# A change to a kernel

A Trainium2 kernel in raw Bass. Each change is traced through the code before it is run; then its result is given, and at the end why.

## The inputs

From the reference program:

~~~python
kernel_name = 'mk_xattn_ffn_d1_seqx_r8_7290b5'
~~~

The reference program's inputs, by name, type and shape:

~~~text
x: float32 [64, 64, 128]
ctx_1024: float32 [64, 64, 128]
L0_xattn_ln_g: float32 [128]
L0_xattn_ln_b: float32 [128]
L0_xattn_cln_g: float32 [128]
L0_xattn_cln_b: float32 [128]
L0_xattn_Wq: float32 [128, 1024]
L0_xattn_Wkv: float32 [128, 128]
L0_xattn_Wo: float32 [1024, 128]
L0_xattn_Wff1: float32 [128, 1024]
L0_xattn_Wff2: float32 [512, 128]
L0_ffn_ln1_g: float32 [128]
L0_ffn_ln1_b: float32 [128]
L0_ffn_ln2_g: float32 [128]
L0_ffn_ln2_b: float32 [128]
L0_ffn_wq: float32 [128, 128]
L0_ffn_bq: float32 [128]
L0_ffn_wk: float32 [128, 128]
L0_ffn_bk: float32 [128]
L0_ffn_wv: float32 [128, 128]
L0_ffn_bv: float32 [128]
L0_ffn_wo: float32 [128, 128]
L0_ffn_bo: float32 [128]
L0_ffn_gate_w: float32 [128, 8]
L0_ffn_gate_b: float32 [8]
L0_ffn_w1: float32 [8, 128, 512]
L0_ffn_b1: float32 [8, 512]
L0_ffn_w2: float32 [8, 512, 128]
L0_ffn_b2: float32 [8, 128]
~~~

## The kernel

This version passes the check below. Parts that the changes do not touch are left out, as marked.

~~~python
from contextlib import ExitStack
import concourse.bass as bass
from concourse import mybir
from concourse.alu_op_type import AluOpType as ALU
F32 = mybir.dt.float32
I32 = mybir.dt.int32
ACT = mybir.ActivationFunctionType
AX_X = mybir.AxisListType.X
P = 128
SEQ = 64
PER_TILE = P // SEQ
TILES = 4
GT = TILES * P
GB = GT // SEQ
HEADS = 16
HP = HEADS // 2
D1 = 64
D2 = P // HEADS
FF = 512
FC = FF // P
EXPERTS = 8
BLOCK = 128
BA = BLOCK // P
WIDE = 128
PAIRS = 3
EPS = 1e-5
SCALE1 = float(D1) ** -0.5
SCALE2 = float(D2) ** -0.5
# ... lines 29 to 48 stand in the diff
            uses += [f"o1a{p - 1}", f"o1b{p - 1}"]
        if attn2 and p:
# ... lines 51 to 58 stand in the diff
        uses += ["X"]
    if attn2:
# ... lines 61 to 79 stand in the diff
    def full(self, name):
        bank = self.bank(name)
        return self.used[bank] + [n for n, b in self.uses if b == bank].index(name) + 1
    def item1(self, p):
        return TILES * self.g + p
    def item2(self, p):
        return TILES * (self.g - 1) + p
def wait(engine, semaphore, value):
    if isinstance(value, int) and value <= 0:
        return
    engine.wait_ge(semaphore, value)
def build(nc, x, ctx_in, wq1, wk1, wv1, wo1, wff1, wff2, wq2, wk2, wv2, wo2, vectors, bv, bo, gate_w,
# ... lines 92 to 100 left out
    with es:
# ... lines 102 to 105 left out
        def sem(name):
            return es.enter_context(nc.semaphore(name))
# ... lines 108 to 117 left out
        vec = sb("vec", [P, 10])
        bv_s = sb("bv_s", [P, P])
        bo_s = sb("bo_s", [P, P])
        gw_s = sb("gw_s", [P, WIDE])
        gb_s = sb("gb_s", [P, EXPERTS])
        ident = sb("ident", [P, P])
        head_mask = sb("head_mask", [P, HEADS])
        below = sb("below", [P, P])
        ones = sb("ones", [P, 256])
# ... lines 127 to 151 left out
        yT = sb("yT", [P, GT])
        x1 = sb("x1", [P, TILES, P])
        z = sb("z", [P, TILES, P])
        hn = sb("hn", [P, TILES, P])
        hnT = sb("hnT", [P, GT])
        q2T = sb("q2T", [P, GT])
        k2T = sb("k2T", [P, GT])
        v2block = sb("v2block", [P, GB, HP + PAIRS - 1, 2, D2 + 1])
        kspread = sb("kspread", [P, 2, PER_TILE, HEADS, SEQ])
        o2 = sb("o2", [P, TILES, P])
        o2T = q2T
        h2T = hnT
# ... lines 164 to 168 left out
        rows_out = sb("rows_out", [P, TILES, ROW])
        logits = sb("logits", [P, TILES, EXPERTS])
        chosen_wide = sb("chosen_wide", [P, WIDE])
        chosen = chosen_wide[:, 0:TILES * EXPERTS].rearrange("p (t e) -> p t e", t=TILES)
        lmax = sb("lmax", [P, TILES])
        rank_count = sb("rank_count", [P, 2, TILES, EXPERTS])
# ... lines 175 to 196 left out
        def from_buffer(buffer, at, shape):
            names = "abcd"[:len(buffer.shape) - 1]
            flat = buffer[:].rearrange(f"p {' '.join(names)} -> p ({' '.join(names)})")
            if len(shape) == 1:
                return flat[:, at:at + shape[0]]
            return flat[:, at:at + shape[0] * shape[1]].rearrange("p (a b) -> p a b", a=shape[0])
        expert_w = [from_buffer(buffer, i * EN, [EN]) for buffer in (oT, kspread) for i in range(SLOTS // 2)]
        block_rows = [from_buffer(qT, i * BA * ROW, [BA, ROW]) for i in range(SLOTS)]
        y_rows = [from_buffer(qT, SLOTS * BA * ROW + i * BLOCK, [BA, P]) for i in range(SLOTS)]
        blockT = [from_buffer(kspread, SLOTS // 2 * EN + i * BLOCK, [BLOCK]) for i in range(2)]
        mid = [from_buffer(ffT, i * FC * BLOCK, [FC, BLOCK]) for i in range(2)]
        score1 = ps("score1", [P, HEADS, SEQ])
# ... lines 209 to 214 stand in the diff
        filled = sem("filled")
        const_step = sem("const_step")
        const_ready = sem("const_ready")
        half_w = sem("half_w")
        var_ready = sem("var_ready")
        rstd_ready = sem("rstd_ready")
        next_var_ready = sem("next_var_ready")
        next_rstd_ready = sem("next_rstd_ready")
        next_shift_ready = sem("next_shift_ready")
        x_once = sem("x_once")
        next_rows = sem("next_rows")
        dve_done = sem("dve_done")
        bank_full = [sem(f"bank_full{i}") for i in range(2)]
        bank_free = [sem(f"bank_free{i}") for i in range(2)]
        score1_full = sem("score1_full")
        score1_free = sem("score1_free")
# ... lines 231 to 235 left out
        exp2_done = sem("exp2_done")
        tr_full = sem("tr_full")
        tr_free = sem("tr_free")
        tanh_done = sem("tanh_done")
# ... lines 240 to 246 stand in the diff
        scattered = sem("scattered")
        experts_in = sem("experts_in")
        block_in = [sem(f"block_in{i}") for i in range(SLOTS)]
        block_turned = sem("block_turned")
# ... lines 251 to 258 left out
        FIRST = dict(attn1=True, attn2=False, prepare=True, route=False)
        SECOND = dict(attn1=True, attn2=True, prepare=True, route=False)
        MID = dict(attn1=True, attn2=True, prepare=True, route=True)
        LAST = dict(attn1=True, attn2=True, prepare=False, route=True)
# ... lines 263 to 269 stand in the diff
            return Step(1, before=lambda b: 1 + in_bank(FIRST, b), **SECOND)
        def at_middle(g, b):
            return 1 + in_bank(FIRST, b) + in_bank(SECOND, b) + (g - 2) * in_bank(MID, b)
        def middle_step(g):
# ... lines 274 to 281 left out
        def wait_read(engine, s, name):
            engine.wait_ge(bank_free[s.bank(name)], s.full(name))
# ... lines 284 to 299 left out
        for kind, (a1, a2) in (("first", (True, False)), ("mid", (True, True)), ("drain", (False, True))):
# ... lines 301 to 311 left out
        def mid_bank(slot, c):
            at = c // 2 * GT + c % 2 * BLOCK
# ... lines 314 to 328 left out
        def put_filling(engine, some):
            engine.wait_ge(filling_at_ready, 1)
            for e in some:
                at = engine.value_load(filling_at[0:1, e:e + 1], min_val=0, max_val=idle_at - BLOCK)
# ... lines 333 to 335 left out
        def _(sp):
# ... lines 337 to 340 left out
            sp.dma_start(vec[:], vectors).then_inc(weights_in, 16)
# ... lines 342 to 348 left out
            for to, of in ((wq2_s, wq2), (wk2_s, wk2), (wv2_s, wv2), (wo2_s, wo2)):
                sp.dma_start(to[:], of).then_inc(weights_in, 16)
            sp.wait_ge(const_ready, 1)
            sp.dma_start(gw_s[:, 0:EXPERTS], gate_w).then_inc(weights_in, 16)
            for to, of in ((bv_s, bv), (bo_s, bo), (gb_s, gate_b)):
                sp.dma_start(to[:], of.partition_broadcast(P)).then_inc(weights_in, 16)
# ... lines 355 to 359 left out
            sp.wait_ge(next_rows, 2 * groups)
            sp.dma_start(expert_all[:, 0:apart, :], experts[0:apart].rearrange("e p n -> p e n")).then_inc(
                experts_in, 16)
            def load_block(s, slot, nth):
                wait(sp, y_ready, s - SLOTS + 1)
                at = sp.value_load(block_at_i[0:1, bass.ds(s, 1)], min_val=0, max_val=idle_at)
# ... lines 366 to 375 left out
        def _(pool):
            steps = [0]
            def step(ins):
                steps[0] += 1
                ins.then_inc(const_step, 1)
                pool.wait_ge(const_step, steps[0])
# ... lines 382 to 413 left out
            def spread(s, p):
                for b in range(PER_TILE):
                    at = (PER_TILE * p + b) * SEQ
                    ins = nc.gpsimd.tensor_tensor(
# ... lines 418 to 420 left out
            def normalise(prob, inv, inv_ready, count, ready):
                pool.wait_ge(inv_ready, count + 1)
                nc.gpsimd.tensor_tensor(prob[:], prob[:], inv[:, :, None].to_broadcast([P, HEADS, SEQ]),
                                        ALU.mult).then_inc(ready, 1)
            def inverse_root(which, n, ready, count, done):
                pool.wait_ge(ready, count)
                nc.gpsimd.tensor_tensor(rstd[which][:, 0:n], var[which][:, 0:n], minus_half[:, 0:n],
                                        ALU.pow).then_inc(done, 1)
            for turn, n in ((1, 2 * TILES), (2, TILES)):
                inverse_root("next", n, next_var_ready, turn, next_rstd_ready)
            def scatter(s):
                for t in range(TILES):
                    nc.gpsimd.indirect_dma_start(
                        out=sorted_in, out_offset=bass.IndirectOffsetOnAxis(ap=position_i[:, t:t + 1], axis=0),
                        in_=rows_out[:, t, :], in_offset=None).then_inc(scattered, 16)
            def body(s):
                if not (s.attn1 or s.attn2):
                    pool.wait_ge(positions_ready, groups)
                    scatter(s)
                    return
                if s.attn2:
                    for turn in (1, 2):
                        inverse_root("rows", TILES, var_ready, 3 * (s.g - 1) + turn, rstd_ready)
# ... lines 444 to 462 stand in the diff
            def block_out(s, slot, nth):
                pool.wait_ge(block_in[slot], 16 * nth)
                pool.wait_ge(expert_w_ready, s + 1)
                wait(pool, y_ready, s)
                rest = block_rows[slot][:, :, RT:RT + P]
                nc.gpsimd.tensor_tensor(rest, rest, expert_w[slot][:, None, EB2:EB2 + P].to_broadcast([P, BA, P]),
                                        ALU.add).then_inc(rest_ready, 1)
# ... lines 470 to 481 left out
        def _(act):
            def take(s, name):
                act.wait_ge(bank_full[s.bank(name)], s.full(name))
                return shared[s.bank(name)]
            def affine(to, bank, gain, bias):
                return nc.scalar.activation(to[:], bank[:], ACT.Identity, bias=vec[:, bias:bias + 1],
                                            scale=vec[:, gain:gain + 1])
            def free(s, name, ins):
                ins.then_inc(bank_free[s.bank(name)], 1)
            def copy_out(which, to, s, p):
                act.wait_ge(tr_full, tr_index(s, which, p) + 1)
                nc.scalar.copy(to[:, 0:HP // 2, :], transposed[:, 0:HP // 2, :])
                nc.scalar.copy(to[:, HP // 2:, :], transposed[:, HP // 2:, :]).then_inc(tr_free, 1)
            def out1(s, p):
                for b in range(PER_TILE):
                    bank = take(s, f"o1{'ab'[b]}{p}")
                    at = p * P + b * SEQ
                    free(s, f"o1{'ab'[b]}{p}",
                         nc.scalar.copy(oT[:, :, at:at + SEQ], bank[:].rearrange("p (h i) -> p h i", h=HP)))
            def normed(src, dst, at):
                for t in range(TILES):
                    last = nc.scalar.activation(dst[:, t, :], src[:, t, :], ACT.Identity,
                                                bias=shift_n["next"][:, at + t:at + t + 1],
                                                scale=rstd["next"][:, at + t:at + t + 1])
                return last
            def next_once(g):
                act.wait_ge(next_shift_ready, 2 * g + 1)
                normed(group_rows(x_s, g), xh, 0).then_inc(x_once, 1)
            def next_context(g):
                normed(group_rows(c_s, g), ch, TILES).then_inc(next_rows, 1)
            def next_twice(g):
                act.wait_ge(next_shift_ready, 2 * g + 2)
                normed(xh, xh, 0).then_inc(next_rows, 1)
# ... lines 515 to 519 left out
            for b, (to, gain, bias) in enumerate(((xnT, LN_G, LN_B), (cnT, CLN_G, CLN_B))):
                act.wait_ge(bank_full[b], 1)
                affine(to, shared[b], gain, bias).then_inc(bank_free[b], 1)
            act.wait_ge(rows_in, 32)
            def tanh(s, p):
                if p:
                    wait_read(act, s, f"fh{p - 1}")
# ... lines 527 to 535 stand in the diff
                    nc.scalar.copy(kblock[0:SEQ, :, 0, :], bank[0:SEQ])
                    free(s, "K", nc.scalar.copy(kblock[SEQ:P, :, 1, :], bank[SEQ:P]))
                    bank = take(s, "V")[:].rearrange("p (b j) -> p b j", b=GB)
                    nc.scalar.copy(vblock[0:SEQ, :, 0, :], bank[0:SEQ])
                    free(s, "V", nc.scalar.copy(vblock[SEQ:P, :, 1, :], bank[SEQ:P]))
                if not (s.attn1 or s.attn2):
                    route_in(s)
                    return
                if s.route and not s.attn1:
# ... lines 545 to 565 stand in the diff
                    if s.attn2 and p:
                        copy_out("2", pT2, s, p - 1)
                    if s.attn1 and p:
                        out1(s, p - 1)
# ... lines 570 to 574 left out
                    if s.prepare and p == 1:
                        next_once(s.g + 1)
                    if s.prepare and p == 2:
# ... lines 578 to 580 left out
                if s.attn1:
                    out1(s, TILES - 1)
                if s.prepare:
                    next_twice(s.g + 1)
# ... lines 585 to 591 stand in the diff
                    free(s, "G", affine(h2T, take(s, "G"), LN2_G, LN2_B))
                if s.prepare:
                    free(s, "C", affine(cnT, take(s, "C"), CLN_G, CLN_B))
            run_pipeline(act, body)
            put_filling(act, range(1, EXPERTS, 2))
            def expert_weights(s, slot):
                wait(act, y_ready, s - SLOTS + 1)
                e = act.value_load(block_expert_i[0:1, bass.ds(s, 1)], min_val=0, max_val=EXPERTS - 1)
                nc.scalar.copy(expert_w[slot], expert_all[:, bass.ds(e, 1), :].rearrange("p e n -> p (e n)")).then_inc(
                    expert_w_ready, 1)
            def turned_in(s, slot):
                act.wait_ge(block_turned, s + 1)
                nc.scalar.activation(blockT[slot % 2], turned_bank(slot), ACT.Identity,
                                     bias=vec[:, LN2_B:LN2_B + 1], scale=vec[:, LN2_G:LN2_G + 1]).then_inc(block_T, 1)
# ... lines 606 to 617 left out
        def _(dve):
            count = {"base": 0, "n": 0}
            def step(ins):
                count["n"] += 1
                ins.then_inc(dve_done, 1)
                dve.wait_ge(dve_done, count["base"] + count["n"])
            def statistics(which, tiles_of_rows, ready, count):
                for t, rows in enumerate(tiles_of_rows):
                    last = nc.vector.bn_stats(stat[which][:, t, :], rows)
                step(last)
                nc.vector.memset(carrier[:], 0.0)
                for t in range(len(tiles_of_rows)):
                    last = nc.vector.bn_aggr(mv[which][:, t, :], stat[which][:, t, :])
                step(last)
                n = len(tiles_of_rows)
                nc.vector.tensor_scalar(var[which][:, 0:n], mv[which][:, 0:n, 1], EPS, None, ALU.add).then_inc(ready, 1)
                dve.wait_ge(ready, count)
            def tiles_in(rows):
# ... lines 636 to 641 stand in the diff
                                                   rstd["rows"][:, t:t + 1], ALU.subtract, ALU.mult)
                return last
            def next_shift(n, count):
                dve.wait_ge(next_rstd_ready, count)
                nc.vector.scalar_tensor_tensor(out=shift_n["next"][:, 0:n], in0=mv["next"][:, 0:n, 0], scalar=-1.0,
                                               in1=rstd["next"][:, 0:n], op0=ALU.mult,
                                               op1=ALU.mult).then_inc(next_shift_ready, 1)
                dve.wait_ge(next_shift_ready, count)
            def next_first(g):
                statistics("next", tiles_in(group_rows(x_s, g)) + tiles_in(group_rows(c_s, g)), next_var_ready,
                           2 * g + 1)
            def next_second(g):
                dve.wait_ge(x_once, g + 1)
                dve.wait_ge(next_rows, 2 * g + 1)
                statistics("next", tiles_in(xh), next_var_ready, 2 * g + 2)
            def less_max(score, mx, prob, free_sem):
                step(nc.vector.reduce_max(mx[:], score[:], AX_X))
                nc.vector.tensor_tensor(prob[:], score[:], mx[:, :, None].to_broadcast([P, HEADS, SEQ]),
                                        ALU.subtract).then_inc(free_sem, 1)
            def invert_sum(prob, sm, inv, ready):
                step(nc.vector.reduce_sum(sm[:], prob[:], AX_X))
                nc.vector.reciprocal(inv[:], sm[:]).then_inc(ready, 1)
            dve.wait_ge(rows0_in, 32)
            next_first(0)
            next_shift(2 * TILES, 1)
            next_second(0)
# ... lines 668 to 672 left out
            def values2_in(s):
                for half, name in enumerate(("v2a", "v2b")):
                    dve.wait_ge(bank_full[s.bank(name)], s.full(name))
                    bank = shared[s.bank(name)][:].rearrange("p (b h c d) -> p b h c d", b=GB // 2, h=HP, c=2)
                    bias = bv_s[:].rearrange("p (h c d) -> p h c d", h=HP, c=2)
                    to = v2block[:, half * GB // 2:(half + 1) * GB // 2, 0:HP, :, 0:D2]
                    for c in range(2):
                        rows = slice(c * SEQ, (c + 1) * SEQ)
                        for b in range(GB // 2):
                            last = nc.vector.tensor_tensor(to[rows, b, :, c, :], bank[rows, b, :, c, :],
                                                           bias[rows, :, c, :], ALU.add)
                    last.then_inc(bank_free[s.bank(name)], 1)
            def out2(s, p):
                dve.wait_ge(bank_full[s.bank(f"o2{p}")], s.full(f"o2{p}"))
# ... lines 687 to 689 left out
                to = o2[:, p, :].rearrange("p (h c d) -> p h c d", h=HP, c=2)
                for b in range(PER_TILE):
                    rows = slice(b * SEQ, (b + 1) * SEQ)
                    last = nc.vector.reciprocal(inv[rows], bank[rows, :, b, :, D2])
                step(last)
                for b in range(PER_TILE):
                    rows = slice(b * SEQ, (b + 1) * SEQ)
                    last = nc.vector.tensor_tensor(to[rows], bank[rows, :, b, :, 0:D2],
                                                   inv[rows][:, :, :, None].to_broadcast([SEQ, HP, 2, D2]), ALU.mult)
                last.then_inc(bank_free[s.bank(f"o2{p}")], 1)
            def gated(s, p):
                dve.wait_ge(tanh_done, s.item1(p) + 1)
                fg, fh = s.bank(f"fg{p}"), s.bank(f"fh{p}")
                ins = nc.vector.scalar_tensor_tensor(out=tanh_g[:], in0=tanh_g[:], scalar=1.0,
                                                     in1=shared[fg][:], op0=ALU.add, op1=ALU.mult)
                ins.then_inc(bank_free[fg], 1)
                wait_read(dve, s, f"fg{p}")
# ... lines 707 to 713 stand in the diff
                step(nc.vector.tensor_tensor(chosen, chosen, first_wins[:, None, :].to_broadcast([P, TILES, EXPERTS]),
                                             ALU.mult))
# ... lines 716 to 722 stand in the diff
                step(nc.vector.tensor_tensor(spots[:], next_at[:, 0:TILES], rank_count[:, 0], ALU.add))
                step(nc.vector.tensor_tensor(spots[:], spots[:], chosen, ALU.mult))
                step(nc.vector.reduce_sum(position[:], spots[:], AX_X))
                nc.vector.tensor_copy(position_i[:], position[:]).then_inc(positions_ready, 1)
# ... lines 727 to 732 stand in the diff
                    g = s.g - 1
                    dve.wait_ge(bank_full[s.bank("Y")], s.full("Y"))
                    ins = nc.vector.tensor_tensor(x1[:], group_rows(x_s, g),
                                                  shared[s.bank("Y")][:].rearrange("p (t d) -> p t d", t=TILES),
# ... lines 737 to 774 stand in the diff
                    dve.wait_ge(bank_full[s.bank("P")], s.full("P"))
                    ins = nc.vector.tensor_tensor(z[:], z[:], shared[s.bank("P")][:].rearrange(
                        "p (t d) -> p t d", t=TILES), ALU.add)
                    ins.then_inc(bank_free[s.bank("P")], 1)
                    wait_read(dve, s, "P")
                    wait(dve, scattered, 16 * TILES * (s.g - 1))
                    norm(z, rows_out[:, :, RN:RN + P], 3 * g + 3).then_inc(h2_ready, 1)
# ... lines 782 to 794 stand in the diff
            per_middle = MIDDLE_VECTOR_STEPS
            with dve.Fori(2, groups - 1) as g:
                count["base"], count["n"] = (g - 2) * per_middle + first_end, 0
                body(middle_step(g))
                assert count["n"] == per_middle, f"MIDDLE_VECTOR_STEPS is {count['n']}"
            count["base"], count["n"] = 0, first_end + (groups - 3) * per_middle
# ... lines 801 to 804 left out
            step(nc.vector.tensor_tensor(rows_of[:], next_at[:, 0], room_at[:], ALU.subtract))
            step(nc.vector.tensor_tensor(compare[:], starts[:, None, :].to_broadcast([P, EXPERTS, blocks]),
                                         rows_of[:, :, None].to_broadcast([P, EXPERTS, blocks]), ALU.is_lt))
            step(nc.vector.reduce_sum(padded[:], compare[:], AX_X))
# ... lines 809 to 821 left out
            def experts_mid(s, slot, nth):
# ... lines 823 to 827 left out
                for c in range(FC):
                    if c % 2 == 0:
                        dve.wait_ge(mid_full, 2 * s + c // 2 + 1)
                    nc.vector.tensor_scalar(mid[slot % 2][:, c, :], mid_bank(slot % 2, c), w[:, EB1 + c:EB1 + c + 1],
                                            0.0, ALU.add, ALU.max).then_inc(mid_ready, 1)
                if not (isinstance(s, int) and s == 0):
                    output(s - 1, (slot - 1) % SLOTS)
            def output(s, slot):
                dve.wait_ge(rest_ready, s + 1)
                dve.wait_ge(y_full, s + 1)
                nc.vector.tensor_tensor(y_rows[slot], y_bank(slot).rearrange("p (a d) -> p a d", a=BA),
                                        block_rows[slot][:, :, RT:RT + P], ALU.add).then_inc(y_ready, 1)
# ... lines 840 to 842 left out
        def _(pe):
            def claim(s, name):
                b = s.bank(name)
                wait(pe, bank_free[b], s.full(name) - 1)
                return shared[b]
            def done(s, name, ins):
                ins.then_inc(bank_full[s.bank(name)], 1)
# ... lines 850 to 853 left out
            def mm(to, lhsT, rhs, start=True, stop=True):
                return nc.tensor.matmul(to, lhsT, rhs, start=start, stop=stop)
# ... lines 856 to 859 left out
            def scores1(s, p):
                wait(pe, score1_free, s.item1(p))
                for h in range(HP):
                    if p == 0 and h >= HP - 2:
                        wait_read(pe, s, f"Q{h}")
                    for b in range(PER_TILE):
                        at = p * P + b * SEQ
# ... lines 867 to 869 left out
            def scores2(s, p):
                wait(pe, score2_free, s.item2(p))
                pe.wait_ge(spread_ready, s.item2(p) + 1)
                for half in range(2):
                    for b in range(PER_TILE):
                        at = p * P + b * SEQ
# ... lines 876 to 879 left out
            def turn_probs(which, s, p):
                prob, ready, item = (prob1, prob1_ready, s.item1(p)) if which == "1" else \
                    (prob2, exp2_done, s.item2(p))
                pe.wait_ge(ready, item + 1)
                wait(pe, tr_free, tr_index(s, which, p))
                for h in range(HP):
                    last = nc.tensor.transpose(transposed[:, h, :], prob[:, 2 * h:2 * h + 2, :], ident[:])
                last.then_inc(tr_full, 1)
            def values1(s, p):
                pe.wait_ge(tr_free, tr_index(s, "1", p) + 1)
                for b in range(PER_TILE):
                    name = f"o1{'ab'[b]}{p}"
                    bank = claim(s, name)
                    done(s, name, mm(bank[:], vblock[:, PER_TILE * p + b], pT1[:, :, b * SEQ:(b + 1) * SEQ]))
            def values2(s, p):
                pe.wait_ge(tr_free, tr_index(s, "2", p) + 1)
                bank = claim(s, f"o2{p}")
                own = PER_TILE * 2 * (D2 + 1)
                for h in range(HP):
                    last = mm(bank[:, h * own:(h + PAIRS) * own], pT2[:, h, :],
                              v2block[:, PER_TILE * p:PER_TILE * (p + 1), h:h + PAIRS].rearrange(
                                  "p b h c d -> p h b (c d)"))
                done(s, f"o2{p}", last)
            pe.wait_ge(const_ready, 1)
            pe.wait_ge(next_rows, 2)
            for b, rows in enumerate((xh, ch)):
                turn(shared[b], rows).then_inc(bank_full[b], 1)
            pe.wait_ge(weights_in, WEIGHTS_IN)
            pe.wait_ge(half_w, 1)
# ... lines 909 to 921 stand in the diff
                        pe.wait_ge(bank_free[b], s.used[b])
                    done(s, "K", mm(claim(s, "K")[:], wk1_s[:].rearrange("p a d -> p (a d)"), cnT[:]))
                    bank = claim(s, "V")
                    for b in range(GB):
# ... lines 926 to 942 stand in the diff
                    for half, name in enumerate(("v2a", "v2b")):
                        bank = claim(s, name)
                        for b in range(GB // 2):
                            last = rows_twice(bank[:, b * P:(b + 1) * P], hnT, half * GB // 2 + b, wv2_s[:])
                        done(s, name, last)
                for p in range(TILES):
                    if s.attn1:
                        scores1(s, p)
                    if s.attn2 and p == 0:
                        project2()
                    if s.attn1:
                        for name, at in ((f"fg{p}", FF), (f"fh{p}", 0)):
                            done(s, name, mm(claim(s, name)[:], wff1_s[:, at + p * P:at + (p + 1) * P], xnT[:]))
                    if s.attn2 and p:
                        turn_probs("2", s, p - 1)
                    if s.attn2:
                        if p == 0:
                            for name in ("v2a", "v2b"):
                                wait_read(pe, s, name)
                        scores2(s, p)
                    if s.attn1 and p:
                        values1(s, p - 1)
                    if s.attn2 and p:
# ... lines 966 to 1004 stand in the diff
                if s.attn2:
                    pe.wait_ge(h2_ready, s.g)
                    done(s, "G", turn(claim(s, "G"), rows_out[:, :, RN:RN + P]))
                if s.prepare:
# ... lines 1009 to 1018 stand in the diff
                wait(pe, block_T, s - 1)
                for a in range(BA):
                    last = nc.tensor.transpose(turned_bank(slot)[:, a * P:(a + 1) * P], block_rows[slot][:, a, RN:RN + P],
                                               ident[:])
                last.then_inc(block_turned, 1)
            def output(s, slot):
                wait(pe, y_ready, s - 1)
                w = expert_w[slot]
                for a in range(BA):
                    for c in range(FC):
                        if a == 0:
                            pe.wait_ge(mid_ready, FC * s + c + 1)
                        last = mm(y_bank(slot)[:, a * P:(a + 1) * P], mid[slot % 2][:, c, a * P:(a + 1) * P],
                                  w[:, EW2 + c * P:EW2 + (c + 1) * P], start=(c == 0), stop=(c == FC - 1))
                last.then_inc(y_full, 1)
            def one_block(s, slot, nth):
# ... lines 1035 to 1038 left out
                wait(pe, mid_ready, FC * (s - 1))
# ... lines 1040 to 1049 left out
def kernel(**inputs):
# ... lines 1051 to 1072 left out
    for name, v in laid.items():
        v = np.ascontiguousarray(v)
        arrays[f"in_{name}"] = v
        args.append(nc.dram_tensor(f"in_{name}", v.shape, mybir.dt.from_np(v.dtype), kind="ExternalInput").ap())
    args.append(nc.dram_tensor("out_x", arrays["in_x"].shape, F32, kind="ExternalOutput").ap())
# ... lines 1078 to 1080 left out
~~~

## The check

Each version is built for the chip and then run in the instruction-level simulator with its race detector on. The run must end, and the outputs must be finite and agree with the reference within bounds. A version can fail by a data race, a semaphore race, a deadlock, NaN or inf, wrong values, a read of memory that it has not written, or a refusal by the build. The simulator fills memory that was never written with NaN and refuses most reads of bytes that still belong to an earlier tile.

## Change 1, to the kernel above

~~~diff
--- before.py
+++ after.py
@@ -29,20 +29,19 @@
 LN_G, LN_B, CLN_G, CLN_B, LN1_G, LN1_B, LN2_G, LN2_B, BQ, BK = range(10)
 EW1, EW2, EB1, EB2, EN = 0, FF, FF + FC * P, FF + FC * P + FC, FF + FC * P + FC + P
 RN, RT, RI, ROW = 0, P, 2 * P, 2 * P + 1
+RANKS_AT = 4
 SLOTS = 6
-def psum_uses(attn1, attn2, prepare, route):
+def psum_uses(attn1, attn2, prepare):
     uses = []
     if attn2:
         uses += ["Y"]
     if attn1:
-        uses += ["K", "V", "Q0"]
-    if route:
-        uses += ["R"]
-    if attn1:
-        uses += [f"Q{h}" for h in range(1, HP)]
+        uses += ["K", "V"] + [f"Q{h}" for h in range(HP)]
+    if attn2:
+        uses += ["H"]
     for p in range(TILES):
         if attn2 and p == 0:
-            uses += ["H", "k2", "q2", "v2a", "v2b"]
+            uses += ["k2", "q2", "v2a", "v2b"]
         if attn1:
             uses += [f"fg{p}", f"fh{p}"]
         if attn1 and p:
@@ -51,8 +50,6 @@
             uses += [f"o2{p - 1}"]
     if attn1:
         uses += [f"o1a{TILES - 1}", f"o1b{TILES - 1}"]
-    if attn1:
-        uses += ["W"]
     if attn2:
         uses += [f"o2{TILES - 1}", "O", "P"]
     if prepare:
@@ -61,19 +58,12 @@
         uses += ["G"]
     if prepare:
         uses += ["C"]
-    if attn2:
-        uses += ["L"]
-    placed, bank = [], 0
-    for name in uses:
-        placed.append((name, bank))
-        if not (attn1 and name in (f"o2{TILES - 1}", "O", "P")):
-            bank = 1 - bank
-    return placed
-MIDDLE_VECTOR_STEPS = 41
+    return [(name, at % 2) for at, name in enumerate(uses)]
+MIDDLE_VECTOR_STEPS = 42
 class Step:
     def __init__(self, g, attn1, attn2, prepare, route, before):
         self.g, self.attn1, self.attn2, self.prepare, self.route = g, attn1, attn2, prepare, route
-        self.uses = psum_uses(attn1, attn2, prepare, route)
+        self.uses = psum_uses(attn1, attn2, prepare)
         self.used = [before(0), before(1)]
     def bank(self, name):
         return dict(self.uses)[name]
@@ -209,6 +199,7 @@
         score2 = ps("score2", [P, HEADS, SEQ])
         transposed = ps("transposed", [P, HP, P])
         shared = [ps(f"shared{i}", [P, GT]) for i in range(2)]
+        side_y, side_router = (score1[:].rearrange("p h j -> p (h j)")[:, b * GT:(b + 1) * GT] for b in range(2))
         weights_in = sem("weights_in")
         rows0_in = sem("rows0_in")
         rows_in = sem("rows_in")
@@ -240,7 +231,12 @@
         hn_ready = sem("hn_ready")
         spread_ready = sem("spread_ready")
         h2_ready = sem("h2_ready")
+        y1_full = sem("y1_full")
+        y1_read = sem("y1_read")
+        logits_full = sem("logits_full")
         chosen_ready = sem("chosen_ready")
+        ranks_full = sem("ranks_full")
+        ranks_read = sem("ranks_read")
         positions_ready = sem("positions_ready")
         filling_at_ready = sem("filling_at_ready")
         blocks_ready = sem("blocks_ready")
@@ -263,7 +259,7 @@
         DRAIN = dict(attn1=False, attn2=True, prepare=False, route=True)
         ROUTE = dict(attn1=False, attn2=False, prepare=False, route=True)
         def in_bank(kind, b):
-            return sum(bank == b for _, bank in psum_uses(**kind))
+            return sum(bank == b for _, bank in psum_uses(kind["attn1"], kind["attn2"], kind["prepare"]))
         def first_step():
             return Step(0, before=lambda b: 1, **FIRST)
         def second_step():
@@ -444,19 +440,22 @@
                     wait_read(pool, s, "k2")
                     spread(s, 0)
                 for p in range(TILES):
-                    if s.prepare and p in (1, 3):
-                        inverse_root("next", 2 * TILES if p == 1 else TILES, next_var_ready,
-                                     2 * (s.g + 1) + (p + 1) // 2, next_rstd_ready)
-                    if s.route and p == TILES - 1:
-                        pool.wait_ge(positions_ready, s.g - 1)
+                    if s.prepare and p == 0:
+                        inverse_root("next", 2 * TILES, next_var_ready, 2 * (s.g + 1) + 1, next_rstd_ready)
                     if s.attn1:
                         normalise(prob1, inv1, inv1_ready, s.item1(p), prob1_ready)
-                    if s.route and p == TILES - 1:
-                        scatter(s)
                     if s.attn2 and p + 1 < TILES:
                         if p:
                             pool.wait_ge(score2_full, s.item2(p - 1) + 1)
                         spread(s, p + 1)
+                if s.prepare:
+                    if s.route:
+                        pool.wait_ge(positions_ready, s.g - 1)
+                    inverse_root("next", TILES, next_var_ready, 2 * (s.g + 1) + 2, next_rstd_ready)
+                elif s.route:
+                    pool.wait_ge(positions_ready, s.g - 1)
+                if s.route:
+                    scatter(s)
                 if s.attn2:
                     inverse_root("rows", TILES, var_ready, 3 * s.g, rstd_ready)
             run_pipeline(pool, body)
@@ -527,9 +526,9 @@
                 bank = take(s, f"fg{p}")
                 nc.scalar.activation(tanh_g[:], bank[:], ACT.Tanh, scale=0.5).then_inc(tanh_done, 1)
             def route_in(s):
-                bank = take(s, "R")[:, 0:2 * WIDE].rearrange("p (w n) -> p w n", w=2)
-                free(s, "R", nc.scalar.copy(rank_count[:].rearrange("p w t e -> p w (t e)"),
-                                            bank[:, :, 0:TILES * EXPERTS]))
+                act.wait_ge(ranks_full, s.g - 1)
+                nc.scalar.copy(rank_count[:].rearrange("p w t e -> p w (t e)"), side_router[:, 0:2 * WIDE].rearrange(
+                    "p (w n) -> p w n", w=2)[:, :, 0:TILES * EXPERTS]).then_inc(ranks_read, 1)
             def body(s):
                 if s.attn1:
                     bank = take(s, "K")[:].rearrange("p (b j) -> p b j", b=GB)
@@ -545,21 +544,21 @@
                     route_in(s)
                 if s.attn1:
                     for h in range(HP):
-                        if s.route and h == 1:
+                        if s.route and h == RANKS_AT:
                             route_in(s)
                         free(s, f"Q{h}", nc.scalar.copy(qT[:, h, :], take(s, f"Q{h}")[:]))
+                if s.attn2:
+                    free(s, "H", affine(hnT, take(s, "H"), LN1_G, LN1_B))
                 for p in range(TILES):
                     if s.attn1 and p:
                         tanh(s, p)
                     if s.attn2 and p == 0:
-                        free(s, "H", affine(hnT, take(s, "H"), LN1_G, LN1_B))
+                        for name, to, bias in (("k2", k2T, BK), ("q2", q2T, BQ)):
+                            free(s, name, nc.scalar.activation(to[:], take(s, name)[:], ACT.Identity,
+                                                               bias=vec[:, bias:bias + 1]))
                     if s.attn1:
                         act.wait_ge(score1_free, s.item1(p) + 1)
                         nc.scalar.activation(prob1[:], prob1[:], ACT.Exp, scale=SCALE1).then_inc(exp1_done, 1)
-                    if s.attn2 and p == 0:
-                        for name, to, bias in (("k2", k2T, BK), ("q2", q2T, BQ)):
-                            free(s, name, nc.scalar.activation(to[:], take(s, name)[:], ACT.Identity,
-                                                               bias=vec[:, bias:bias + 1]))
                     if s.attn1 and p == 0:
                         tanh(s, p)
                         copy_out("1", pT1, s, p)
@@ -585,7 +584,8 @@
                 if s.attn2:
                     free(s, "O", nc.scalar.copy(o2T[:], take(s, "O")[:]))
                 if s.attn1:
-                    free(s, "W", nc.scalar.copy(yT[:], take(s, "W")[:]))
+                    act.wait_ge(y1_full, s.g + 1)
+                    nc.scalar.copy(yT[:], side_y).then_inc(y1_read, 1)
                 if s.prepare:
                     free(s, "X", affine(xnT, take(s, "X"), LN_G, LN_B))
                 if s.attn2:
@@ -636,6 +636,8 @@
                 return [rows[:, t, :] for t in range(TILES)]
             def norm(src, dst, count):
                 statistics("rows", tiles_in(src), var_ready, count)
+                return normed(src, dst, count)
+            def normed(src, dst, count):
                 dve.wait_ge(rstd_ready, count)
                 for t in range(TILES):
                     last = nc.vector.tensor_scalar(dst[:, t, :], src[:, t, :], mv["rows"][:, t, 0:1],
@@ -707,7 +709,11 @@
                 dve.wait_ge(bank_full[fh], s.full(f"fh{p}"))
                 ins = nc.vector.tensor_tensor(ffT[:, p, :], tanh_g[:], shared[fh][:], ALU.mult)
                 ins.then_inc(bank_free[fh], 1)
-            def choose():
+            def choose(s):
+                dve.wait_ge(logits_full, s.g - 1)
+                step(nc.vector.tensor_tensor(
+                    logits[:], side_router[:, 0:TILES * EXPERTS].rearrange("p (t e) -> p t e", t=TILES),
+                    gb_s[:, None, :].to_broadcast([P, TILES, EXPERTS]), ALU.add))
                 over = lmax[:, :, None].to_broadcast([P, TILES, EXPERTS])
                 step(nc.vector.reduce_max(lmax[:], logits[:], AX_X))
                 step(nc.vector.tensor_tensor(chosen, logits[:], over, ALU.is_equal))
@@ -716,7 +722,7 @@
                 step(nc.vector.reduce_max(lmax[:], chosen, AX_X))
                 nc.vector.tensor_tensor(chosen, chosen, over, ALU.is_equal).then_inc(chosen_ready, 1)
             def positions(s):
-                wait_read(dve, s, "R")
+                dve.wait_ge(ranks_read, s.g - 1)
                 dve.wait_ge(chosen_ready, s.g - 1)
                 for t in range(TILES):
                     step(nc.vector.tensor_tensor(next_at[:, t + 1], next_at[:, t], rank_count[:, 1, t], ALU.add))
@@ -727,6 +733,7 @@
                 step(nc.vector.tensor_copy(next_at[:, 0], next_at[:, TILES]))
             def body(s):
                 if not (s.attn1 or s.attn2):
+                    choose(s)
                     positions(s)
                     return
                 if s.attn2:
@@ -737,38 +744,41 @@
                                                   ALU.add)
                     ins.then_inc(bank_free[s.bank("Y")], 1)
                     wait_read(dve, s, "Y")
-                    step(norm(x1, z, 3 * g + 1))
+                    statistics("rows", tiles_in(x1), var_ready, 3 * g + 1)
+                    if s.route:
+                        choose(s)
+                    step(normed(x1, z, 3 * g + 1))
                     norm(z, hn, 3 * g + 2).then_inc(hn_ready, 1)
                     dve.wait_ge(hn_ready, s.g)
                     step(nc.vector.tensor_tensor(z[:], z[:], bo_s[:, None, :].to_broadcast([P, TILES, P]), ALU.add))
+                if s.prepare:
+                    next_first(s.g + 1)
                 for p in range(TILES):
                     if s.attn1:
                         dve.wait_ge(score1_full, s.item1(p) + 1)
                         less_max(score1, max1, prob1, score1_free)
                     if s.attn1 and p:
                         gated(s, p)
+                    if s.attn2 and p == 0:
+                        values2_in(s)
                     if s.attn1:
                         dve.wait_ge(exp1_done, s.item1(p) + 1)
                         invert_sum(prob1, sum1, inv1, inv1_ready)
-                    if s.attn2 and p == 0:
-                        values2_in(s)
-                    if s.route and p == 0:
-                        positions(s)
                     if s.attn1 and p == 0:
                         gated(s, p)
-                    if s.prepare and p == 3:
-                        next_shift(TILES, 2 * s.g + 4)
+                    if s.prepare and p == 0:
+                        next_shift(2 * TILES, 2 * s.g + 3)
                     if s.attn2:
                         dve.wait_ge(score2_full, s.item2(p) + 1)
                         less_max(score2, max2, prob2, score2_free)
                         if p:
                             out2(s, p - 1)
-                    if s.prepare and p == 0:
-                        next_first(s.g + 1)
-                    if s.prepare and p == 1:
-                        next_shift(2 * TILES, 2 * s.g + 3)
-                    if s.prepare and p == 2:
-                        next_second(s.g + 1)
+                if s.prepare:
+                    next_second(s.g + 1)
+                if s.route:
+                    positions(s)
+                if s.prepare:
+                    next_shift(TILES, 2 * s.g + 4)
                 if s.attn2:
                     out2(s, TILES - 1)
                     g = s.g - 1
@@ -782,13 +792,6 @@
                     dve.wait_ge(h2_ready, s.g)
                     step(nc.vector.tensor_scalar(rows_out[:, :, RI], rows_out[:, :, RI], float(GT), None, ALU.add))
                     nc.vector.tensor_tensor(rows_out[:, :, RT:RT + P], x1[:], z[:], ALU.add)
-                    dve.wait_ge(bank_full[s.bank("L")], s.full("L"))
-                    nc.vector.tensor_tensor(
-                        logits[:], shared[s.bank("L")][:, 0:TILES * EXPERTS].rearrange("p (t e) -> p t e", t=TILES),
-                        gb_s[:, None, :].to_broadcast([P, TILES, EXPERTS]), ALU.add).then_inc(
-                            bank_free[s.bank("L")], 1)
-                    wait_read(dve, s, "L")
-                    choose()
             body(first_step())
             body(second_step())
             first_end = count["n"]
@@ -909,13 +912,13 @@
             def body(s):
                 def ranks():
                     pe.wait_ge(chosen_ready, s.g - 1)
-                    bank = claim(s, "R")
-                    mm(bank[:, 0:WIDE], below[:], chosen_wide[:])
-                    done(s, "R", mm(bank[:, WIDE:2 * WIDE], ones[:, 0:P], chosen_wide[:]))
+                    mm(side_router[:, 0:WIDE], below[:], chosen_wide[:])
+                    mm(side_router[:, WIDE:2 * WIDE], ones[:, 0:P], chosen_wide[:]).then_inc(ranks_full, 1)
                 if s.attn2:
                     if not s.attn1:
                         for b in range(2):
                             pe.wait_ge(bank_free[b], s.used[b])
+                    pe.wait_ge(y1_read, s.g)
                     done(s, "Y", turn(claim(s, "Y"), yT[:].rearrange("p (t d) -> p t d", t=TILES)))
                 if s.attn1:
                     for b in range(2):
@@ -926,17 +929,22 @@
                         last = rows_twice(bank[:, b * D1:(b + 1) * D1], cnT, b, wv1_s[:])
                     done(s, "V", last)
                     for h in range(HP):
-                        if s.route and h == 1:
+                        if s.route and h == RANKS_AT:
                             ranks()
                         done(s, f"Q{h}", mm(claim(s, f"Q{h}")[:], wq1_s[:, h * P:(h + 1) * P], xnT[:]))
                 elif s.route:
                     ranks()
                 if not (s.attn1 or s.attn2):
-                    wait_read(pe, s, "R")
+                    pe.wait_ge(ranks_read, s.g - 1)
                     return
-                def project2():
+                if s.attn2:
                     pe.wait_ge(hn_ready, s.g)
                     done(s, "H", turn(claim(s, "H"), hn))
+                if s.attn1 and s.attn2:
+                    pe.wait_ge(y1_read, s.g)
+                if s.attn1 and s.route:
+                    pe.wait_ge(ranks_read, s.g - 1)
+                def project2():
                     wait_read(pe, s, "H")
                     done(s, "k2", mm(claim(s, "k2")[:], wk2_s[:], hnT[:]))
                     done(s, "q2", mm(claim(s, "q2")[:], wq2_s[:], hnT[:]))
@@ -966,39 +974,39 @@
                         values2(s, p - 1)
                     if s.attn1:
                         turn_probs("1", s, p)
-                if s.attn2:
-                    turn_probs("2", s, TILES - 1)
-                if s.attn1:
-                    values1(s, TILES - 1)
                 def w_part(chunks):
                     if s.attn1:
                         for c in chunks:
                             lhsT, rhs = (wff2_s[:, c, :], ffT[:, c, :]) if c < FC else \
                                 (wo1_s[:, c - FC, :], oT[:, c - FC, :])
-                            last = mm(shared[s.bank("W")][:], lhsT, rhs, start=(c == 0), stop=(c == FC + HP - 1))
+                            last = mm(side_y, lhsT, rhs, start=(c == 0), stop=(c == FC + HP - 1))
                         if chunks[-1] == FC + HP - 1:
-                            done(s, "W", last)
+                            last.then_inc(y1_full, 1)
                 if s.attn1:
-                    claim(s, "W")
+                    pe.wait_ge(score1_free, s.item1(TILES))
+                    wait_read(pe, s, f"fh{TILES - 1}")
                 w_part(range(0, FC))
                 if s.attn2:
+                    turn_probs("2", s, TILES - 1)
+                if s.attn1:
+                    values1(s, TILES - 1)
+                if s.attn2:
                     values2(s, TILES - 1)
-                if s.attn1 and not s.attn2:
+                if s.attn1:
                     for name in (f"o1a{TILES - 1}", f"o1b{TILES - 1}"):
-                        if s.bank(name) != s.bank("W"):
-                            wait_read(pe, s, name)
+                        wait_read(pe, s, name)
                 w_part(range(FC, FC + 2))
                 if s.attn2:
                     wait_read(pe, s, f"o2{TILES - 1}")
                     done(s, "O", turn(claim(s, "O"), o2))
-                w_part(range(FC + 2, FC + 4))
+                w_part(range(FC + 2, FC + 3))
                 if s.attn2:
                     wait_read(pe, s, "O")
                     bank = claim(s, "P")
                     for t in range(TILES):
                         last = mm(bank[:, t * P:(t + 1) * P], o2T[:, t * P:(t + 1) * P], wo2_s[:])
                     done(s, "P", last)
-                w_part(range(FC + 4, FC + HP))
+                w_part(range(FC + 3, FC + HP))
                 if s.prepare:
                     pe.wait_ge(next_rows, 2 * s.g + 4)
                     done(s, "X", turn(claim(s, "X"), xh))
@@ -1009,10 +1017,11 @@
                     done(s, "C", turn(claim(s, "C"), ch))
                 if s.attn2:
                     wait_read(pe, s, "G")
-                    bank = claim(s, "L")
+                    if s.route:
+                        pe.wait_ge(ranks_read, s.g - 1)
                     for t in range(TILES):
-                        last = mm(bank[:, t * EXPERTS:t * EXPERTS + WIDE], h2T[:, t * P:(t + 1) * P], gw_s[:])
-                    done(s, "L", last)
+                        last = mm(side_router[:, t * EXPERTS:t * EXPERTS + WIDE], h2T[:, t * P:(t + 1) * P], gw_s[:])
+                    last.then_inc(logits_full, 1)
             run_pipeline(pe, body)
             def turn_block(s, slot, nth):
                 pe.wait_ge(block_in[slot], 16 * nth)
~~~

### Trace

1. The diff, hunk by hunk.
- `psum_uses` loses `route`, R, W and L, moves H after Q7, and alternates banks strictly. `RANKS_AT = 4`. `MIDDLE_VECTOR_STEPS` goes from 41 to 42.
- `side_y` and `side_router` are the two 512-column halves of `score1`.
- New semaphores: `y1_full`, `y1_read`, `logits_full`, `ranks_full`, `ranks_read`.
- `in_bank` uses the new signature.
- Pool: the first "next" root moves to p=0. The second root, the positions wait and the scatter move after the loop.
- ACT: `route_in` reads `side_router`. H moves before the loop, k2/q2 before the exp, and yT comes from `side_y`.
- DVE: `norm` is split, `choose` moves into the next step, and `next_first` moves before the loop. `next_shift`, `next_second`, `positions` and `values2_in` also move.
- PE: ranks, H, W and logits are re-aimed, with new waits.

2. Space and legality. `score1` is 16*64 = 1024 fp32 per partition, 4 KiB, two banks. Each half is 512 fp32, exactly one 2 KiB bank. The logits reach column 3*8+128 = 152 and the ranks reach 256, so no matmul crosses a bank. Readers of the halves are ACT and DVE, both allowed on PSUM.

3. Bank sequence. For MID: Y, K, V, Q0..7, H (12), k2, q2, v2a, v2b (16), eight fg/fh (24), six o1 and three o2 (33), o1a3, o1b3 (35), o2 3, O, P (38), X, G, C (41). Bank 0 has 21 uses and bank 1 has 20. PE claims in that order: `scores1`, `project2`, fg/fh, `values1(p-1)`, `values2(p-1)`. FIRST has 10+8+8+2 = 28, so 14 each. C of one MID step and Y of the next both use bank 0; `claim` waits for `full-1`, so C is read first. `in_bank` counts the same lists.

4. DVE step count. The logits add was formerly a `then_inc` on the L bank and is now a `step`. All other moved steps keep their number, so 41+1 = 42. In the ROUTE step `choose` runs outside the Fori. This closes.

5. `side_y`: can the W matmuls overwrite scores still being read? PE waits `score1_free` at `s.item1(TILES)` = 4g+4, which follows the fourth `less_max` of step g. ffT is covered by `wait_read(pe, s, "fh3")`, and oT by the reads of o1a3 and o1b3. The accumulation starts only at c=0, and nothing else writes that bank before c=11. ACT waits `y1_full` g+1. PE of step g+1 waits `y1_read` g+1 before Y and again before `scores1`. In DRAIN, g=groups, and that count has been reached by LAST.

6. `side_router` in time. Step 1 writes logits (`logits_full`=1) after its scores are freed. Step 2 DVE waits `logits_full` 1, reads, then raises `chosen_ready` to 1. PE waits on that before ranks, so logits are read before the overwrite. ACT waits `ranks_full` 1 and raises `ranks_read`. PE waits `ranks_read` s.g-1 = 1 before `scores1(2,0)`. In DRAIN ranks precede logits, which wait `ranks_read` groups-1. ROUTE has s.g = groups+1, and `logits_full` has risen groups times. This closes on every trip.

7. SBUF around routing. `rank_count` is rewritten by ACT at step g after `ranks_full`. That follows `chosen_ready` g-1, which DVE raises after the previous `positions`. `chosen_wide` is rewritten after `positions` saw `ranks_read`. `position_i` is rewritten after the `scattered` wait of the previous step's last norm.

8. Could DVE and Pool wait on each other? Step g DVE: `next_second`, `positions`, `next_shift`. Pool: `positions_ready`, root 2g+4, scatter, rows root 3g. DVE's `next_shift` needs the Pool root, which needs `positions_ready`, already raised. The last norm waits `scattered` 64(g-1), issued before the rows root. `x_once` needs shift 2g+3, issued at p=0 after Pool's root, whose variance comes from `next_first` before the loop. No cycle.

9. Could ACT, PE and DVE lock at p=0? PE: `scores1`, k2, q2, v2a, v2b. ACT takes k2 and q2 before waiting `score1_free`; PE issues them without needing exp. DVE takes v2a/v2b before `invert_sum`, and PE needs only free banks. PE reaches the `side_y` matmuls after `turn_probs("1",3)`; fg3/fh3 were issued earlier, so `gated(3)` can run. No cycle.

10. H earlier: `h2T = hnT`. Does ACT's H write overtake the logits read? H is issued on PE after the previous logits matmuls, which complete in program order by the Trainium skill's TensorE page. `hn_ready` depends on `statistics`, `choose` and Pool's rows roots, none of which needs H.

11. `next_first` before the loop lets Pool write `rstd["next"][:,0:8]` sooner. The last reader is ACT's `next_twice` of the previous step. For g>=1 Pool follows `next_var_ready`, DVE follows Y full, Y follows `y1_read`, and ACT issues that copy after `next_twice`. Ordered.

12. Step 0 has no Y. `next_first(1)` raises `next_var_ready` to 3 and Pool writes rstd columns 0..3, while ACT's prologue `next_twice(0)` reads them after shift 2. The printed lines give DVE no wait on `next_rows` 2, and `x_s` rows of group 1 also need `rows_in`. Formerly `score1_full` and `exp1_done` supplied both. DVE lines 668 to 672 and parts of Pool's and ACT's prologues are left out, so this is neither closed nor proved. `shift_n` is safe, since `gated` waits on `tanh_done`, which ACT issues later.

13. Tail. The expert stage reuses PSUM after ROUTE. PE waits `ranks_read` and has waited G's read, while y1 and logits have been read. The omitted bank maps cannot be checked further.

14. Weighing. The riskiest new access is the `side_router` cycle of logits, ranks and scores, closed by `pe.wait_ge(ranks_read, s.g - 1)`. The only open place is step 12, a possible race on `rstd["next"]` or `x_s` at step 0, whose deciding prologue lines are unseen. The printed steady state is ordered throughout, so the forecast leans to a pass, with a data race as the alternative.

Verdict before the run: it passes the check (chance of passing: 64 in 100).

### Result

The version failed with a data race.

~~~text
RaceCondition: Single-core race (core 0)
WRITE(rstd_next) without proper synchronization with prior op READ(rstd_next) which is Activation instruction #9, but this WRITE is only synchronized with Activation instructions through #8.
Prior Instruction I-812 : ACT Activation wait:S[next_shift_ready]>=2 out=[dt.float32@xh_set:[[512, 128], [1, 128]]] in=[dt.float32@xh_set:[[512, 128], [1, 128]], dt.float32@shift_next_set:[[8, 128], [1, 1]], dt.float32@rstd_next_set:[[8, 128], [1, 1]], 0] func=ActivationFunctionType.Identity 
Current Instruction I-460 :  PL TensorTensor wait:S[next_var_ready]>=3 out=[dt.float32@rstd_next_set:[[8, 128], [1, 8]]] in=[dt.float32@var_next_set:[[8, 128], [1, 8]], dt.float32@minus_half_set:[[8, 128], [1, 8]]] op=AluOpType.pow  update:S[next_rstd_ready]++1
Prior Instruction Traceback:
  File 
~~~

## Trying a fix

Step 12 found it: I-812 is `next_twice(0)`, waiting `next_shift_ready` 2; I-460 is Pool's step-0 root after `next_var_ready` 3. DVE must wait for `next_rows` 2 before `next_first(1)`, and for `rows_in` 32, the same step's other open read.

~~~diff
--- before.py
+++ after.py
@@ -793,4 +793,6 @@
                     step(nc.vector.tensor_scalar(rows_out[:, :, RI], rows_out[:, :, RI], float(GT), None, ALU.add))
                     nc.vector.tensor_tensor(rows_out[:, :, RT:RT + P], x1[:], z[:], ALU.add)
+            dve.wait_ge(rows_in, 32)
+            dve.wait_ge(next_rows, 2)
             body(first_step())
             body(second_step())
~~~

`next_twice(0)` raises `next_rows` to 2, so DVE's variances and Pool's write follow the read. Later steps have the `y1_read` chain. PE already needs that count before step 0's scores, so no cycle appears, and the waits add no `dve_done` count. The next `next_rows` increment follows the third shift. Left: `rows_in` is raised by unseen lines, and the first race may hide another in the moved routing or PSUM accesses. Chance of passing: 77 in 100.

The patched version failed with a data race.

~~~text
RaceCondition: Single-core race (core 0)
WRITE(x1) without proper synchronization with prior op READ(x1) which is DVE instruction #226, but this WRITE is only synchronized with DVE instructions through #225.
Prior Instruction I-2205 : DVE TensorTensor wait:S[dve_done]>=45 out=[dt.float32@rows_out_set+128:[[1028, 128], [257, 4], [1, 128]]] in=[dt.float32@x1_set:[[512, 128], [1, 512]], dt.float32@z_set:[[512, 128], [1, 512]]] op=AluOpType.add 
Current Instruction I-2218 : DVE TensorTensor out=[dt.float32@x1_set:[[512, 128], [1, 512]]] in=[dt.float32@x_s_set:R[DVE_tmp_2227][[4096, 128], [1, 512]], dt.float32@shared0_set:[[512, 128], [1, 512]]] op=AluOpType.add  update:S[bank_free0]++1
~~~

### A second try, on top of the first

The first try's cause stands: its `rstd_next` race is gone and another, which it hid, now shows. I-2205, DVE instruction #226, is the step's last add, reading `x1` and `z` into `rows_out`; it raises no semaphore. I-2218 is the next step's add into `x1`, synchronized with DVE only through #225. Its `Y` wait follows PE and ACT work that never counts #226. The change set this off by deleting the `L` logits add behind I-2205 together with `wait_read(dve, s, "L")`, whose count covered both instructions, and `choose()` with its `step` waits. The repair must supply one completion wait after the final add. `step` does so for `x1`, `z` and `rows_out` alike. It adds one count to each middle trip, so `MIDDLE_VECTOR_STEPS` becomes 43; `first_end` takes SECOND's extra count itself.

~~~diff
--- before.py
+++ after.py
@@ -60,5 +60,5 @@
         uses += ["C"]
     return [(name, at % 2) for at, name in enumerate(uses)]
-MIDDLE_VECTOR_STEPS = 42
+MIDDLE_VECTOR_STEPS = 43
 class Step:
     def __init__(self, g, attn1, attn2, prepare, route, before):
@@ -792,5 +792,5 @@
                     dve.wait_ge(h2_ready, s.g)
                     step(nc.vector.tensor_scalar(rows_out[:, :, RI], rows_out[:, :, RI], float(GT), None, ALU.add))
-                    nc.vector.tensor_tensor(rows_out[:, :, RT:RT + P], x1[:], z[:], ALU.add)
+                    step(nc.vector.tensor_tensor(rows_out[:, :, RT:RT + P], x1[:], z[:], ALU.add))
             dve.wait_ge(rows_in, 32)
             dve.wait_ge(next_rows, 2)
~~~

DVE now waits for #226 before the next step begins, so `x1` is overwritten only after its read. The wait is on DVE's own finished work and cannot form a cycle. The count is 42 + 1 = 43, asserted at build, and the later bases use it. other deleted waits have visible replacements, among them `y1_read`, `logits_full` and `ranks_read`. A race in the moved routing or in a left-out tail line remains possible. Chance of passing: 80 in 100.

The patched version passed the check.

The last run confirms the missing order on `x1`; the patched version was not run on a chip. Both reported faults are cured, and the change's structure stays. "DVE must wait [...] for `rows_in` 32" is not shown: it guesses that left-out lines 668 to 672 do not already order the `x_s` read. If they do, it is redundant. The final `step` gives up DVE's freedom to start the next step before that add completes.

## Why change 1 failed

The race message supplies the rule: a write must be synchronised with the earlier reads of the bytes it overwrites. `next_rows` 1, awaited in `next_second(0)`, covers only the four activations of `next_once` and four of `next_context`. Before the change `score1_full` supplied 2, through PE's `pe.wait_ge(next_rows, 2)`.

The second message applies this within one engine: DVE's program order is not counted as completion, so an overwrite needs a wait that counts the earlier read, or an explicit drain. The later waits at `L` had supplied it.

The Trainium skill's architecture page calls unsynchronised access to the same memory a real hazard, since engines run in parallel. If Pool won the first race, a chip could compute wrong input rows in `xh`, in their second normalisation. How often is not run.

The trace in hindsight. Step 12 reached the exact pair and the lost `score1_full` and `exp1_done` cover, then left it open, and step 14 leaned to a pass. That weighed a hoped-for wait above a protection the diff visibly removes. The printed `dve.wait_ge(next_rows, 2 * g + 1)` gives 1 for g=0, and no printed wait of DVE or Pool in the failing version asks for 2 before that write.

Step 12's second suspicion, `x_s` rows of group 1 without `rows_in`, was never reported.

Step 11's ordering for g>=1 holds: `yT` is copied after `next_twice` on ACT, and Y waits for `y1_read`. Its limit to g>=1 was the sign that step 0 needed an answer.

The trace never asked what the removed `wait_read(dve, s, "L")` had covered. The second run answered that, so step 14's "ordered throughout" is false, and so is its "The only open place is step 12". Step 4's 42 matched the lines as written, but a closed count says nothing of an instruction that has no `step`.

To carry over. When a producer is hoisted out of a pipelined loop, list the waits it used to run behind and recount them for the first step, where the chain that orders later steps may not exist. Check the buffer's last reader on every engine, the writer's own included, against the highest semaphore value that the writer's waits cover, directly or through another engine's waits. When a wait is deleted, list every earlier instruction that its count also covered.
